# A change to a kernel

A Trainium2 kernel in raw Bass. Each change is traced through the code before it is run; then its result is given, and at the end why.

## The inputs

From the reference program:

~~~python
kernel_name = 'mk_xattn_ffn_d1_seqx_r4_5bc9c3'
~~~

The reference program's inputs, by name, type and shape:

~~~text
x: float32 [4, 512, 512]
ctx_2048: float32 [4, 512, 512]
L0_ffn_W1: float32 [2048, 512]
L0_ffn_W2: float32 [512, 2048]
L0_ffn_W3: float32 [2048, 512]
~~~

## The kernel

This version passes the check below. Parts that the changes do not touch are left out, as marked.

~~~python
from contextlib import ExitStack, contextmanager
import concourse.bass as bass
from concourse import mybir
F32 = mybir.dt.float32
F16 = mybir.dt.float16
I32 = mybir.dt.int32
ALU = mybir.AluOpType
ACT = mybir.ActivationFunctionType
AX_X = mybir.AxisListType.X
RMAX = bass.bass_isa.ReduceOp.max
P = 128
FP8_MAX = 448.0
ACT_EPS, W_EPS, LN_EPS = 1e-4, 1e-6, 1e-5
EXPONENT = 0x7F800000
ONE = 1 << 23
ROUNDER = 1.5 * 2.0 ** 20
LEAST_NORMAL = 2.0 ** -6
Z_SCALE = 2.0 ** 11
class Count:
    def __init__(self):
        self.base, self.n = 0, 0
    def next(self):
        self.n += 1
        return self.base + self.n
    @contextmanager
    def loop(self, index, trips, each):
        base, n = self.base, self.n
        self.base, self.n = base + index * each + n, 0
# ... lines 29 to 31 left out
def cols(t, start, n):
    return t[:, bass.ds(start, n)]
def blocks(ap):
    return ap.rearrange("p (k n) -> p k n", n=P)
def xattn_ffn(nc, x, ctx_w, w1, w2, w3, eye32_in, eye16_in, had_in, out):
    NB, S, D = x.shape
    H = w1.shape[0]
    KC = D // P
    TI = S // P
    HC = H // P
    assert D == 512 and S == 512 and KC == 4 and TI == 4 and HC == 16 and NB >= 3
    SLOTS = 4
    AHEAD = 5
    Q_FROM = 4
    NQ = 2 * TI
    W2_PER_CHUNK = 4
    G_FROM = 11
    PRODUCTS_AT = (4, 5, 7, 8)
    TURN_AT = 2
    UNIT_AT = (1, 2, 4, 5, 9, 10, 12, 13)
    x_rows = x.rearrange("b s d -> (b s) d")
    ctx_rows = ctx_w.rearrange("b s d -> (b s) d")
    out_rows = out.rearrange("b s d -> (b s) d")
    with ExitStack() as stack:
        def sb(name, shape, dt):
            return stack.enter_context(nc.sbuf_tensor(name, shape, dt))
        def sem(name):
            return stack.enter_context(nc.semaphore(name))
# ... lines 60 to 86 left out
        mv2 = sb("mv2", [P, TI, 2], F32)
        rs1 = sb("rs1", [P, TI], F32)
        rs2 = sb("rs2", [P, TI], F32)
# ... lines 90 to 111 left out
        ps_g = stack.enter_context(nc.psum_tensor("ps_g", [P, 2, 512], F32))
        ps_u = stack.enter_context(nc.psum_tensor("ps_u", [P, 2, 512], F32))
        ps_d = stack.enter_context(nc.psum_tensor("ps_d", [P, 2, 512], F32))
        ps_x = stack.enter_context(nc.psum_tensor("ps_x", [P, 2, 512], F32))
# ... lines 116 to 143 left out
        q_stored = sem("q_stored")
# ... lines 145 to 159 left out
        root_done = sem("root_done")
# ... lines 161 to 163 left out
        def alone(eng):
            eng.wait_ge(const_in, 48)
        def par(b):
            return b % 2
        def x_tile(b, i):
            return cols(x_sb, (par(b) * TI + i) * D, D)
        def d_bank(i):
            return ps_d[:].rearrange("p k n -> p (k n)")[:, bass.ds(i % 2 * 512, 512)]
        def gate_steps(eng, j0, j1, body, counter=None, each=0):
            trips = (j1 - j0) // 2
            if trips > 1:
                with eng.Fori(0, trips) as r, (counter or Count()).loop(r, trips, 2 * each):
                    for k in range(2):
                        body(j0 + k + r * 2, (j0 + k) % 2, k + r * 2)
            for j in range(j0 + 2 * trips if trips > 1 else j0, j1):
                body(j, j % 2, j - j0)
        def root_event(b, i):
            if isinstance(b, int) and b == 0:
                return 0 if i is None else 1
            return (b - 1) * (TI + 1) + 2 + (0 if i is None else i + 1)
        block = stack.enter_context(nc.Block())
        @block.sync
        def _(sp):
            def load_batch(b):
                for i in range(TI):
                    if not (isinstance(b, int) and b == 0):
                        sp.wait_ge(ctx_read, b * TI + i + 1 - TI)
                        alone(sp)
                        sp.wait_ge(ctx_in[i], b * 16)
# ... lines 193 to 203 left out
            def store_batch(b):
                for i in range(TI):
                    sp.wait_ge(out_ready, b * TI + (i + 1) + 2)
                    sp.dma_start(out_rows[bass.ds(b * S + i * P, P), :], x_tile(b, i)).then_inc(y_out[i], 16)
            def load_w2(dc, hq, wait):
                if wait:
                    sp.wait_ge(w2_turned, dc * 4 + hq - SLOTS + 1)
                    sp.wait_ge(sq_done, dc * 4 + hq - SLOTS + 1)
                sp.dma_start(ring[:, hq, :], w2[bass.ds(dc * P, P), hq * 512:(hq + 1) * 512]).then_inc(w_in[hq], 16)
            def load_w13(j, k, wait):
                for w, src in enumerate((w1, w3)):
                    slot = 2 * k + w
                    if wait:
                        sp.wait_ge(w13_turned, j * 2 + w - SLOTS + 1)
                    sp.dma_start(ring[:, slot, :], src[bass.ds(j * P, P), :]).then_inc(w_in[slot], 16)
            load_batch(0)
# ... lines 220 to 227 left out
            for j in range(2):
                for w in range(2):
                    sp.wait_ge(w2_turned, 4 * KC - SLOTS + 2 * j + w + 1)
                    sp.wait_ge(sq_done, 4 * KC - SLOTS + 2 * j + w + 1)
                load_w13(j, j, False)
            load_batch(1)
# ... lines 234 to 244 left out
        def _(pe):
            def turn_w2(t, hq):
                pe.wait_ge(w_in[hq], t // 4 * 16 + 16)
                if t > 0:
                    pe.wait_ge(w2_staged, t)
                for k in range(4):
                    last = nc.tensor.transpose(ps_d[:, 0, k * P:(k + 1) * P],
                                               ring[:, hq, k * P:(k + 1) * P], eye32[:])
                last.then_inc(w2_turned, 1)
            def mix_w2(t):
                pe.wait_ge(w2_staged, t + 1)
                if t > 0:
                    pe.wait_ge(w2_stored, t)
                nc.tensor.matmul(ps_d[:, 1, :], had[:], stage[:, t % 2, :],
                                 start=True, stop=True).then_inc(w2_mixed, 1)
            def turn_w13(j, k, first=False):
                for w in range(2):
                    pe.wait_ge(w_scaled, j * 2 + w + 1)
                    if first:
                        pe.wait_ge(w2_stored, HC)
                    else:
                        pe.wait_ge(w13_lo_done, j * 2 + (w - 1))
                    for c in range(KC):
                        last = nc.tensor.transpose(ps_d[:, w, c * P:(c + 1) * P],
                                                   ring[:, 2 * k + w, c * P:(c + 1) * P], eye32[:])
                    last.then_inc(w13_turned, 1)
            def turn_q(b, u, k, free):
                pe.wait_ge(q_done, b * NQ + u + 1)
                if free is not None:
                    pe.wait_ge(*free)
                for c in range(KC):
                    last = nc.tensor.transpose(ps_x[:, k, 0:D // 2].bitcast(F16)[:, c * P:(c + 1) * P],
                                               qb[:, k, c * P:(c + 1) * P], eye16[:])
                last.then_inc(q_turned, 1)
            def block_product(b, i, kb, bank):
                nc.tensor.matmul(bank, qt_x[:, kb, bass.ds(i * P, P)], qt_ctx[:, kb, :],
                                 start=True, stop=True).then_inc(g_ready, 1)
            def turn_z(b, i, free):
                pe.wait_ge(zlo_done, b * TI + i + 1)
                if free is not None:
                    pe.wait_ge(*free)
                for s in range(2):
                    for c in range(KC):
                        last = nc.tensor.transpose(ps_x[:, s, 0:D // 2].bitcast(F16)[:, c * P:(c + 1) * P],
                                                   z_hl[:, s, c * P:(c + 1) * P], eye16[:])
                last.then_inc(z_turned, 1)
            def project(bank, w, j, done):
                n = 0
                for c in range(KC):
                    for wt, zt in ((w13_hi, zt_hi), (w13_hi, zt_lo), (w13_lo, zt_hi)):
                        last = nc.tensor.matmul(bank, wt[:, w, c, bass.ds(j * P, P)], zt[:, c, :],
                                                start=n == 0, stop=n == 3 * KC - 1)
                        n += 1
                last.then_inc(done, 1)
            def gate_phase(b, weights, following):
                pe.wait_ge(zt_stored, b * TI + TI)
                alone(pe)
                def chunk(j, k, prep, unit, product):
                    pe.wait_ge(silu_done, b * HC + j + 1)
                    project(ps_g[:, k, :], 0, j, gate_ready)
                    if product is not None:
                        n, bank = product
                        pe.wait_ge(q_stored, (b + 1) * NQ + NQ - 1 + bank)
                        pe.wait_ge(g_used, (b + 1) * TI * KC + n - 1)
                        block_product(b + 1, 0, n, ps_x[:, bank, :])
                    pe.wait_ge(hid_done, b * HC + j + 1)
                    project(ps_u[:, k, :], 1, j, up_ready)
                    if unit is not None:
                        turn_q(b + 1, unit, k, (q_stored, (b + 1) * NQ + unit - 1))
                    if prep:
                        turn_w13(j + AHEAD, (k + AHEAD) % 2)
                f = following
                gate_steps(pe, 0, Q_FROM, lambda j, k, n: chunk(j, k, weights, None, None))
                gate_steps(pe, Q_FROM, G_FROM, lambda j, k, n: chunk(j, k, weights, n if f else None, None))
                if f:
                    chunk(G_FROM, G_FROM % 2, False, NQ - 1, (0, 0))
                    gate_steps(pe, G_FROM + 1, G_FROM + KC,
                               lambda j, k, n: chunk(j, k, False, None, (n + 1, (k + 1) % 2)))
                    chunk(HC - 1, (HC - 1) % 2, False, None, None)
                else:
                    gate_steps(pe, G_FROM, HC, lambda j, k, n: chunk(j, k, False, None, None))
            def down_phase(b, first, following):
                if first:
                    pe.wait_ge(w13_lo_done, 2 * HC)
                def tile(i, last_tile):
                    pe.wait_ge(out_ready, b * TI + i + 1)
                    n = 0
                    for c in range(HC):
                        pe.wait_ge(hlo_done, b * HC + (c + 1) + 2)
                        if first:
                            pe.wait_ge(w2_lo_done, c + 1)
                        for ht, s in ((h_hi, 0), (h_hi, 1), (h_lo, 0)):
                            last = nc.tensor.matmul(d_bank(i), ht[:, bass.ds(i * P + c * S, P)], w2r[:, c, s, :],
                                                    start=n == 0, stop=n == 3 * HC - 1)
                            n += 1
                        if following and c == TURN_AT:
                            turn_z(b + 1, i, None)
                        if following and not last_tile and c in PRODUCTS_AT:
                            kb = PRODUCTS_AT.index(c)
                            g = (b + 1) * TI * KC + i * KC + (KC + kb)
                            if kb < 2:
                                pe.wait_ge(zt_stored, (b + 1) * TI + i + 1)
                            else:
                                pe.wait_ge(g_used, g - 1)
                            block_product(b + 1, i + 1, kb, ps_x[:, kb % 2, :])
                    last.then_inc(down_ready, 1)
                with pe.Fori(0, TI - 1) as i:
                    tile(i, False)
                tile(TI - 1, True)
            pe.wait_ge(const_in, 48)
            for t in range(HC):
                turn_w2(t, t % 4)
                if t:
                    mix_w2(t - 1)
                if t in UNIT_AT:
                    u = UNIT_AT.index(t)
                    turn_q(0, u, u % 2, (q_stored, u - 1) if u >= 2 else None)
            mix_w2(HC - 1)
            pe.wait_ge(q_stored, NQ)
            def first_products(i):
                for kb in range(KC):
                    g = i * KC + kb
                    if g >= 4:
                        pe.wait_ge(g_used, g - 3)
                    block_product(0, i, kb, (ps_g if kb < 2 else ps_u)[:, kb % 2, :])
            first_products(0)
            for i in range(1, TI):
                first_products(i)
                turn_w13(i - 1, (i - 1) % 2, first=i == 1)
            for i in range(TI):
                turn_z(0, i, (zt_stored, i) if i else None)
            for j in range(TI - 1, AHEAD):
                turn_w13(j, j % 2)
            pe.wait_ge(g_used, TI * KC)
            gate_phase(0, True, True)
            down_phase(0, True, True)
            with pe.Fori(1, NB - 1) as b:
                gate_phase(b, False, True)
                down_phase(b, False, True)
            gate_phase(NB - 1, False, False)
            down_phase(NB - 1, False, False)
        @block.scalar
        def _(act):
            def store_q(b, u, k, dst, i):
                act.wait_ge(q_turned, b * NQ + u + 1)
                nc.scalar.copy(dst[:, :, bass.ds(i * P, P)],
                               blocks(ps_x[:, k, 0:D // 2].bitcast(F16))).then_inc(q_stored, 1)
            def split_w13(j):
                for w in range(2):
                    act.wait_ge(w13_turned, j * 2 + w + 1)
                    nc.scalar.copy(w13_hi[:, w, :, bass.ds(j * P, P)], blocks(ps_d[:, w, :])).then_inc(w13_hi_done, 1)
            def norm_w13(j, k):
                for w in range(2):
                    slot = 2 * k + w
                    act.wait_ge(w_in[slot], (KC + 1) * 16 + (j - k) * 8)
                    act.wait_ge(sq_done, j * 2 + (w + HC))
                    nc.scalar.activation(junk[:], ring[:, slot, :], ACT.Square,
                                         accum_out=cols(sq13, j * 2 + w, 1)).then_inc(sq_done, 1)
            def scale_w13(j, k):
                act.wait_ge(sc13_done, j + 1)
                for w in range(2):
                    tile = ring[:, 2 * k + w, :]
                    nc.scalar.mul(tile, tile, cols(sc13, j * 2 + w, 1)).then_inc(w_scaled, 1)
            def z_high(b, i, k):
                act.wait_ge(zn_done, b * TI + i + 1)
                if not (isinstance(b, int) and b == 0 and isinstance(i, int) and i == 0):
                    act.wait_ge(z_turned, b * TI + i)
                nc.scalar.mul(z_hl[:, 0, :], zb[:, k, :], Z_SCALE).then_inc(zhi_done, 1)
            def store_z(b, i):
                act.wait_ge(z_turned, b * TI + i + 1)
                for s, dst in enumerate((zt_hi, zt_lo)):
                    last = nc.scalar.copy(dst[:, :, bass.ds(i * P, P)], blocks(ps_x[:, s, 0:D // 2].bitcast(F16)))
                last.then_inc(zt_stored, 1)
            def gate_phase(b, weights, following):
                def chunk(j, k, prep, q):
                    s = (k + AHEAD + 1) % 2
                    act.wait_ge(gate_ready, b * HC + j + 1)
                    act.wait_ge(hlo_done, b * HC + j + 1)
                    nc.scalar.activation(hid[:, k, :], ps_g[:, k, :], ACT.Silu,
                                         scale=cols(silu_sc, j, 1)).then_inc(silu_done, 1)
                    if prep > 1:
                        norm_w13(j + (AHEAD + 1), s)
                    if following and isinstance(j, int) and j == HC - 1:
                        z_high(b + 1, 0, 0)
                    act.wait_ge(hid_done, b * HC + (j + 1) + 2)
                    nc.scalar.copy(cols(h_hi, j * S, S), hid[:, k, :]).then_inc(hhi_done, 1)
                    if q is not None:
                        u, dst, i = q
                        store_q(b + 1, u, k, dst, i)
                    if prep:
                        split_w13(j + AHEAD)
                    if prep > 1:
                        scale_w13(j + (AHEAD + 1), s)
                def w2_high(c, slot):
                    act.wait_ge(w2_scaled, c + 1)
                    nc.scalar.copy(w2r[:].rearrange("p c s n -> p (c s n)")[:, bass.ds(c * 2 * D, D)],
                                   ring[:, slot, :]).then_inc(w2_hi_done, 1)
                both, one = (2, 1) if weights else (0, 0)
                f = following
                def q_of(n):
                    return (n, qt_ctx, n) if f else None
                def q_of_x(n):
                    return (n + TI, qt_x, n) if f else None
                gate_steps(act, 0, Q_FROM, lambda j, k, n: chunk(j, k, both, None))
                gate_steps(act, Q_FROM, Q_FROM + TI, lambda j, k, n: chunk(j, k, both, q_of(n)))
                gate_steps(act, Q_FROM + TI, G_FROM - 1, lambda j, k, n: chunk(j, k, both, q_of_x(n)))
                chunk(G_FROM - 1, (G_FROM - 1) % 2, one, q_of_x(TI - 2))
                def product_chunk(j, k, n, q=None):
                    chunk(j, k, False, q)
                    if weights:
                        for c in range(W2_PER_CHUNK):
                            w2_high(n * W2_PER_CHUNK + c, c % SLOTS)
                product_chunk(G_FROM, G_FROM % 2, 0, q_of_x(TI - 1))
                gate_steps(act, G_FROM + 1, HC - 1, lambda j, k, n: product_chunk(j, k, n + 1))
                chunk(HC - 1, (HC - 1) % 2, False, None)
            def down_phase(b):
                with act.Fori(0, TI - 1) as i:
                    store_z(b + 1, i)
                    z_high(b + 1, i + 1, 0)
                store_z(b + 1, TI - 1)
            for t in range(HC):
                dc, hq = t // 4, t % 4
                act.wait_ge(w_in[hq], dc * 16 + 16)
                if t:
                    act.wait_ge(sq_done, t)
                nc.scalar.activation(junk[:], ring[:, hq, :], ACT.Square,
                                     accum_out=sq2[:, t:t + 1]).then_inc(sq_done, 1)
                act.wait_ge(w2_turned, t + 1)
                if t >= 2:
                    act.wait_ge(w2_mixed, t - 1)
                nc.scalar.copy(stage[:, t % 2, :], ps_d[:, 0, :]).then_inc(w2_staged, 1)
                if t:
                    s = t - 1
                    act.wait_ge(w2_mixed, s + 1)
                    nc.scalar.copy(w2_f32c[:, 4 * (s % 4):4 * (s % 4) + 4, (s // 4) * P:(s // 4 + 1) * P],
                                   blocks(ps_d[:, 1, :])).then_inc(w2_stored, 1)
                if t in UNIT_AT:
                    u = UNIT_AT.index(t)
                    store_q(0, u, u % 2, qt_ctx if u < TI else qt_x, u % TI)
            act.wait_ge(w2_mixed, HC)
            nc.scalar.copy(w2_f32c[:, HC - 4:HC, (KC - 1) * P:KC * P], blocks(ps_d[:, 1, :])).then_inc(w2_stored, 1)
            norm_w13(0, 0)
            def first_w13(j):
                scale_w13(j, j % 2)
                norm_w13(j + 1, (j + 1) % 2)
                split_w13(j)
            for j in range(TI - 1):
                first_w13(j)
            for i in range(TI):
                z_high(0, i, i % 2)
                store_z(0, i)
            for j in range(TI - 1, AHEAD):
                first_w13(j)
            scale_w13(AHEAD, AHEAD % 2)
            gate_phase(0, True, True)
            down_phase(0)
            with act.Fori(1, NB - 1) as b:
                gate_phase(b, False, True)
                down_phase(b)
            gate_phase(NB - 1, False, False)
        @block.gpsimd
        def _(pool):
            step = Count()
            def block_max(event, start, n):
                pool.wait_ge(camax_done, event + 1)
                alone(pool)
                nc.gpsimd.partition_all_reduce(cols(cmax, start, n), cols(camax, start, n), P, RMAX).then_inc(cmax_done, 1)
            def round_tile(b, u, k):
                pool.wait_ge(v_done, b * NQ + u + 1)
                nc.gpsimd.tensor_tensor(zb[:, k, :], zb[:, k, :], mb[:, k, :], ALU.add).then_inc(pool_step, 1)
                if not (isinstance(b, int) and b == 0 and u < 2):
                    pool.wait_ge(q_turned, b * NQ + u - 1)
                pool.wait_ge(pool_step, step.next())
                nc.gpsimd.tensor_tensor(qb[:, k, :], zb[:, k, :], mb[:, k, :], ALU.subtract).then_inc(q_done, 1)
            def butterfly(dc, n):
                stride, op = 1 << (n // 2), (ALU.add, ALU.subtract)[n % 2]
                a = w2_f32c[:, :, dc * P:(dc + 1) * P]
                src, dst = (a, fly[:]) if n // 2 % 2 == 0 else (fly[:], a)
                sv = src.rearrange("p (a t r) d -> p a t r d", t=2, r=stride)
                dv = dst.rearrange("p (a t r) d -> p a t r d", t=2, r=stride)
                if n == 0:
                    pool.wait_ge(w2_stored, 4 * dc + 4)
                    if dc:
                        pool.wait_ge(fly_done, dc)
                elif n % 2 == 0:
                    pool.wait_ge(pool_step, step.base + step.n)
                if stride == 1:
                    o, x0, x1 = dv[:, :, n % 2, 0, :], sv[:, :, 0, 0, :], sv[:, :, 1, 0, :]
                elif stride == 8:
                    o, x0, x1 = dv[:, 0, n % 2, :, :], sv[:, 0, 0, :, :], sv[:, 0, 1, :, :]
                else:
                    o, x0, x1 = dv[:, :, n % 2, :, :], sv[:, :, 0, :, :], sv[:, :, 1, :, :]
                last = nc.gpsimd.tensor_tensor(o, x0, x1, op)
                if n < 7:
                    last.then_inc(pool_step, 1)
                    step.next()
                else:
                    last.then_inc(fly_done, 1)
            def w2_scale(c):
                if c == 0:
                    pool.wait_ge(fly_done, KC)
                if c >= SLOTS:
                    pool.wait_ge(w2_lo_done, c - SLOTS + 1)
                nc.gpsimd.tensor_tensor(ring[:, c % SLOTS, :], cols(w2_f32, c * D, D),
                                        cols(rowmul, c, 1).broadcast_to([P, D]), ALU.mult).then_inc(w2_scaled, 1)
            def inverse_root(event, root):
                pool.wait_ge(var_done, event + 1)
                n = root.shape[1]
                nc.gpsimd.tensor_tensor(root, ve[:, 0:n], half[:, 0:n], ALU.pow).then_inc(root_done, 1)
            nc.gpsimd.memset(half[:], -0.5).then_inc(pool_step, 1)
            pool.wait_ge(pool_step, step.next())
            block_max(0, 0, KC)
            for i in range(1, TI):
                block_max(i, i * KC, KC)
                round_tile(0, i - 1, (i - 1) % 2)
            inverse_root(root_event(0, None), rs1[:])
            for u in range(TI - 1, NQ):
                round_tile(0, u, u % 2)
            for dc in range(2):
                for n in range(8):
                    butterfly(dc, n)
            inverse_root(root_event(0, 0), rs2[:])
            for n in range(8):
                butterfly(2, n)
            block_max(TI, 0, TI * KC)
            for n in range(8):
                butterfly(3, n)
            inverse_root(root_event(1, None), rs1[:])
            for u in range(NQ):
                round_tile(1, u, u % 2)
            pool.wait_ge(peaks_done, 1)
            nc.gpsimd.partition_all_reduce(gpeaks[:], peaks[:], P, RMAX).then_inc(gpeaks_done, 1)
            pool.wait_ge(rowmul_done, 1)
            pool.wait_ge(w13_turned, 2 * HC)
            for c in range(HC):
                w2_scale(c)
            for i in range(TI):
                inverse_root(root_event(1, i), rs2[:, 0:1])
            with pool.Fori(2, NB) as b:
                block_max(b + (TI - 1), 0, TI * KC)
                inverse_root(root_event(b, None), rs1[:])
                with step.loop(b - 2, NB - 2, NQ), pool.Fori(0, NQ // 2) as r, step.loop(r, NQ // 2, 2):
                    for k in range(2):
                        round_tile(b, r * 2 + k, k)
                for i in range(TI):
                    inverse_root(root_event(b, i), rs2[:, 0:1])
        @block.vector
        def _(dve):
            step = Count()
            def variance(var):
                nc.vector.tensor_scalar(ve[:, 0:var.shape[1]], var, LN_EPS, None, ALU.add).then_inc(var_done, 1)
            def row_stats(src, mv):
                alone(dve)
                nc.vector.bn_stats(bn[:], src).then_inc(dve_step, 1)
                dve.wait_ge(dve_step, step.next())
                alone(dve)
                nc.vector.bn_aggr(mv, bn[:]).then_inc(dve_step, 1)
                dve.wait_ge(dve_step, step.next())
                alone(dve)
            def x_stats(b, tiles):
                for i in tiles:
                    dve.wait_ge(x_in[i], b * 16 + 16)
                    row_stats(x_tile(b, i), mv1[:, i, :])
            def context_max(tiles):
                a, n = tiles.start, len(tiles)
                nc.vector.tensor_reduce(cols(camax, a * KC, n * KC),
                                        cols(ctx_sb, a * D, n * D).rearrange("p (k n) -> p k n", n=P), AX_X, ALU.max,
                                        apply_absolute_value=True).then_inc(camax_done, 1)
            def inverse_scales(peak, eps, safe, inverse, scales):
                nc.vector.tensor_scalar(safe, peak, eps, None, ALU.max).then_inc(dve_step, 1)
                dve.wait_ge(dve_step, step.next())
                nc.vector.reciprocal(inverse, safe).then_inc(dve_step, 1)
                nc.vector.tensor_scalar(scales, safe, 1.0 / FP8_MAX, None, ALU.mult).then_inc(dve_step, 1)
                step.next()
                dve.wait_ge(dve_step, step.next())
                nc.vector.tensor_scalar(inverse, inverse, FP8_MAX, None, ALU.mult).then_inc(dve_step, 1)
                dve.wait_ge(dve_step, step.next())
            def context_scales(event, start, n):
                dve.wait_ge(cmax_done, event + 1)
                c = cols(cmax, start, n)
                inverse_scales(c, W_EPS, cols(camax, start, n), c, cols(sw, start, n))
            def scale_and_rounders(src, inverse, k, done, reached):
                z = zb[:, k, :]
                nc.vector.tensor_tensor(blocks(z), blocks(src), inverse.unsqueeze(2).broadcast_to([P, KC, P]),
                                        ALU.mult).then_inc(done, 1)
                dve.wait_ge(done, reached())
                nc.vector.tensor_scalar(mb[:, k, :].bitcast(I32), z.bitcast(I32), EXPONENT, None,
                                        ALU.bitwise_and).then_inc(dve_step, 1)
                dve.wait_ge(dve_step, step.next())
                nc.vector.tensor_scalar(mb[:, k, :], mb[:, k, :], LEAST_NORMAL, ROUNDER, ALU.max,
                                        ALU.mult).then_inc(v_done, 1)
            def buffers_free(b, u):
                dve.wait_ge(q_done, b * NQ + u - 1)
            def quantise_context(b, i, k):
                scale_and_rounders(cols(ctx_sb, i * D, D), cols(cmax, i * KC, KC), k, ctx_read, lambda: b * TI + i + 1)
            def normalise_tokens(b, i, k):
                nc.vector.tensor_scalar(zb[:, k, :], x_tile(b, i), mv1[:, i, 0:1], rs1[:, i:i + 1], ALU.subtract,
                                        ALU.mult).then_inc(dve_step, 1)
                dve.wait_ge(dve_step, step.next())
                nc.vector.tensor_reduce(xamax[:], blocks(zb[:, k, :]), AX_X, ALU.max,
                                        apply_absolute_value=True).then_inc(dve_step, 1)
                step.next()
            def quantise_tokens(i, k):
                dve.wait_ge(dve_step, step.base + step.n)
                inverse_scales(xamax[:], ACT_EPS, safe[:], rq[:], cols(sx, i * KC, KC))
                scale_and_rounders(zb[:, k, :], rq[:], k, dve_step, step.next)
            def block_scales():
                shape = [P, TI, KC, TI]
                a = sx[:].rearrange("p (i k) -> p i k", i=TI).unsqueeze(3).broadcast_to(shape)
                w = sw[:].rearrange("p (n k) -> p k n", n=TI).unsqueeze(1).broadcast_to(shape)
                nc.vector.tensor_tensor(coef[:].rearrange("p (i k n) -> p i k n", i=TI, k=KC), a, w,
                                        ALU.mult).then_inc(dve_step, 1)
                dve.wait_ge(dve_step, step.next())
                alone(dve)
            def add_product(b, i, kb, bank):
                g = (b * TI + i) * KC + kb
                dve.wait_ge(g_ready, g + 1)
                if not isinstance(g, int) or g > 0:
                    dve.wait_ge(g_used, g)
                for nb in range(TI):
                    y = cols(x_sb, (par(b) * TI + i) * D + nb * P, P)
                    last = nc.vector.scalar_tensor_tensor(
                        out=y, in0=bank[:, nb * P:(nb + 1) * P], scalar=cols(coef, (i * KC + kb) * TI + nb, 1),
                        in1=y, op0=ALU.mult, op1=ALU.add)
                last.then_inc(g_used, 1)
            def y_stats(b, i, mv):
                dve.wait_ge(g_used, (b * TI + i) * KC + KC)
                row_stats(x_tile(b, i), mv)
            def normalise(b, i, k, mv, root, free):
                if free is not None:
                    dve.wait_ge(zlo_done, free)
                nc.vector.tensor_scalar(zb[:, k, :], x_tile(b, i), mv, root, ALU.subtract,
                                        ALU.mult).then_inc(zn_done, 1)
            def z_low(b, i, k):
                dve.wait_ge(zhi_done, b * TI + i + 1)
                dve.wait_ge(zn_done, b * TI + i + 1)
                nc.vector.scalar_tensor_tensor(out=z_hl[:, 1, :], in0=zb[:, k, :], scalar=Z_SCALE, in1=z_hl[:, 0, :],
                                               op0=ALU.mult, op1=ALU.subtract).then_inc(zlo_done, 1)
            def bits(dst, src, n, m, done):
                nc.vector.tensor_scalar(dst.bitcast(I32), src.bitcast(I32), float(n), float(m), ALU.mult,
                                        ALU.add).then_inc(done, 1)
            def scales_w13(j):
                dve.wait_ge(sq_done, j * 2 + (2 + HC))
                t = cols(tb13, j * 2, 2)
                nc.vector.tensor_scalar(t.bitcast(I32), cols(sq13, j * 2, 2).bitcast(I32), 24, 23,
                                        ALU.logical_shift_right, ALU.logical_shift_left).then_inc(dve_step, 1)
                dve.wait_ge(dve_step, step.next())
                bits(cols(silu_sc, j, 1), cols(tb13, j * 2, 1), 1, 39 * ONE, dve_step)
                bits(cols(hid_sc, j, 1), cols(tb13, j * 2, 1), -1, 169 * ONE, dve_step)
                step.next()
                step.next()
                bits(cols(sc13, j * 2, 2), t, -1, 204 * ONE, sc13_done)
            def low_w13(j):
                for w in range(2):
                    dve.wait_ge(w13_hi_done, j * 2 + w + 1)
                    at = (slice(None), w, slice(None), bass.ds(j * P, P))
                    nc.vector.tensor_tensor(w13_lo[at], blocks(ps_d[:, w, :]), w13_hi[at],
                                            ALU.subtract).then_inc(w13_lo_done, 1)
# ... lines 703 to 707 left out
            def hidden_low(b, j, k):
                dve.wait_ge(hhi_done, b * HC + j + 1)
                nc.vector.tensor_tensor(cols(h_lo, j * S, S), hid[:, k, :], cols(h_hi, j * S, S),
                                        ALU.subtract).then_inc(hlo_done, 1)
            def w2_low(c, slot):
                dve.wait_ge(w2_hi_done, c + 1)
                flat = w2r[:].rearrange("p c s n -> p (c s n)")
                nc.vector.tensor_tensor(flat[:, bass.ds(c * 2 * D + D, D)], ring[:, slot, :],
                                        flat[:, bass.ds(c * 2 * D, D)], ALU.subtract).then_inc(w2_lo_done, 1)
            def weight_scales():
                dve.wait_ge(w_scaled, 2 * HC)
                bits(sc13[:], tb13[:], 1, 50 * ONE, dve_step)
                dve.wait_ge(dve_step, step.next())
                pair = sc13[:].rearrange("p (j w) -> p w j", w=2)
                nc.vector.tensor_tensor(rowmul[:], pair[:, 0, :], pair[:, 1, :], ALU.mult).then_inc(dve_step, 1)
                dve.wait_ge(dve_step, step.next())
                dve.wait_ge(sq_done, HC)
                nc.vector.tensor_reduce(peaks[:, 0:1], sq2[:], AX_X, ALU.max).then_inc(dve_step, 1)
                dve.wait_ge(dve_step, step.next())
                nc.vector.tensor_reduce(peaks[:, 1:2], rowmul[:], AX_X, ALU.max).then_inc(peaks_done, 1)
                dve.wait_ge(gpeaks_done, 1)
                nc.vector.tensor_scalar(gs[:, 0:1].bitcast(I32), gpeaks[:, 0:1].bitcast(I32), 24, 23,
                                        ALU.logical_shift_right, ALU.logical_shift_left).then_inc(dve_step, 1)
                dve.wait_ge(dve_step, step.next())
                bits(gs[:, 1:2], gs[:, 0:1], -1, 198 * ONE, dve_step)
                bits(gs[:, 2:3], gs[:, 0:1], 1, 50 * ONE, dve_step)
                bits(gs[:, 3:4], gpeaks[:, 1:2], -1, 254 * ONE, dve_step)
                step.next()
                step.next()
                dve.wait_ge(dve_step, step.next())
                nc.vector.tensor_scalar(rowmul[:], rowmul[:], gs[:, 3:4], gs[:, 1:2], ALU.mult,
                                        ALU.mult).then_inc(rowmul_done, 1)
                nc.vector.tensor_scalar(outmul[:], gpeaks[:, 1:2], 2.0 ** 30 / float(H) ** 0.5, gs[:, 2:3], ALU.mult,
                                        ALU.mult).then_inc(dve_step, 1)
                dve.wait_ge(dve_step, step.next())
            def gate_phase(b, weights, following):
                def chunk(j, k, prep, ahead, between, after):
                    ahead()
                    if prep:
                        low_w13(j + (AHEAD - 1))
                    hidden(b, j, k)
                    if prep > 1:
                        scales_w13(j + (AHEAD + 1))
                    between()
                    hidden_low(b, j, k)
                    after()
                def nothing():
                    pass
                both, one = (2, 1) if weights else (0, 0)
                p = 3 * weights
                q0 = Q_FROM - 1
                if not following:
                    gate_steps(dve, 0, HC, lambda j, k, n: chunk(j, k, 0, nothing, nothing, nothing))
                    return
                for i in range(TI):
                    dve.wait_ge(ctx_in[i], b * 16 + 32)
                context_max(range(TI))
                chunk(0, 0, both, nothing, nothing, nothing)
                context_scales(b + TI, 0, TI * KC)
                chunk(1, 1, both, nothing, nothing, lambda: x_stats(b + 1, (0, 1)))
                chunk(2, 0, both, nothing, nothing, lambda: x_stats(b + 1, (2, 3)))
                variance(mv1[:, :, 1])
                def context_unit(j, k, n):
                    def unit():
                        buffers_free(b + 1, n)
                        quantise_context(b + 1, n, (k + 1) % 2)
                    chunk(j, k, both, unit, nothing, nothing)
                gate_steps(dve, q0, q0 + TI, context_unit, step, p + 1)
                dve.wait_ge(root_done, root_event(b + 1, None) + 1)
                alone(dve)
                def token_start(i):
                    buffers_free(b + 1, TI + i)
                    normalise_tokens(b + 1, i, i % 2)
                token_start(0)
                for i in range(TI):
                    chunk(q0 + TI + i, (q0 + i) % 2, both if i < TI - 1 else one, lambda: quantise_tokens(i, i % 2),
                          (lambda: token_start(i + 1)) if i < TI - 1 else nothing, nothing)
                block_scales()
                if weights:
                    low_w13(HC - 1)
                    weight_scales()
                def product_chunk(j, k, n):
                    def convert():
                        for c in range(W2_PER_CHUNK):
                            w2_low(n * W2_PER_CHUNK + c, c % SLOTS)
                    chunk(j, k, 0, lambda: add_product(b + 1, 0, n, ps_x[:, (k + 1) % 2, :]), nothing,
                          convert if weights else nothing)
                gate_steps(dve, G_FROM, G_FROM + KC, product_chunk)
                y_stats(b + 1, 0, mv2[:, 0, :])
                variance(mv2[:, 0, 1:2])
                dve.wait_ge(root_done, root_event(b + 1, 0) + 1)
                normalise(b + 1, 0, 0, mv2[:, 0, 0:1], rs2[:, 0:1], (b + 1) * TI)
                chunk(HC - 1, (HC - 1) % 2, 0, nothing, lambda: z_low(b + 1, 0, 0), nothing)
            def down_phase(b, following):
                def z_of(i):
                    dve.wait_ge(root_done, root_event(b + 1, i) + 1)
                    normalise(b + 1, i, 0, mv2[:, 0, 0:1], rs2[:, 0:1], (b + 1) * TI + i)
                    z_low(b + 1, i, 0)
                def store(i):
                    dve.wait_ge(down_ready, b * TI + i + 1)
                    y = x_tile(b, i)
                    nc.vector.scalar_tensor_tensor(out=y, in0=d_bank(i), scalar=outmul[:, 0:1], in1=y,
                                                   op0=ALU.mult, op1=ALU.add).then_inc(out_ready, 1)
                with dve.Fori(0, TI - 1) as i, step.loop(i, TI - 1, 2 * following):
                    if following:
                        for kb in range(KC):
                            add_product(b + 1, i + 1, kb, ps_x[:, kb % 2, :])
                        y_stats(b + 1, i + 1, mv2[:, 0, :])
                        variance(mv2[:, 0, 1:2])
                        z_of(i + 1)
                    store(i)
                store(TI - 1)
# ... lines 820 to 823 left out
            for i in range(TI):
# ... lines 825 to 831 left out
                if i == TI - 2:
                    x_stats(0, range(TI))
                    variance(mv1[:, :, 1])
            dve.wait_ge(root_done, root_event(0, None) + 1)
            for i in range(TI):
                buffers_free(0, TI + i)
                normalise_tokens(0, i, i % 2)
                quantise_tokens(i, i % 2)
            block_scales()
            for i in range(TI):
                for kb in range(KC):
                    add_product(0, i, kb, (ps_g if kb < 2 else ps_u)[:, kb % 2, :])
                scales_w13(i)
                if i:
                    low_w13(i - 1)
                y_stats(0, i, mv2[:, i, :])
            variance(mv2[:, :, 1])
            dve.wait_ge(root_done, root_event(0, 0) + 1)
            for i in range(TI):
                normalise(0, i, i % 2, mv2[:, i, 0:1], rs2[:, i:i + 1], i - 1 if i > 1 else None)
                z_low(0, i, i % 2)
            for j in range(TI - 1, AHEAD):
                scales_w13(j + 1)
                if j < AHEAD - 1:
                    low_w13(j)
            gate_phase(0, True, True)
            down_phase(0, True)
            with dve.Fori(1, NB - 1) as b:
                with step.loop(b - 1, NB - 2, 4 + TI * 2 + TI * 1 + TI * 8 + 1 + TI * 2):
                    gate_phase(b, False, True)
                    down_phase(b, True)
            gate_phase(NB - 1, False, False)
            down_phase(NB - 1, False)
_INS = ["x", "ctx_2048", "L0_ffn_W1", "L0_ffn_W2", "L0_ffn_W3"]
def kernel(**inputs):
# ... lines 867 to 879 left out
    for name, a in [(n, _np.ascontiguousarray(inputs[n])) for n in _INS] + list(consts.items()):
        arrays[f"in_{name}_dram"] = a
        aps[name] = nc.dram_tensor(f"in_{name}_dram", a.shape, _mybir.dt.from_np(a.dtype), kind="ExternalInput").ap()
    shape = inputs["x"].shape
    out = nc.dram_tensor("out_0_dram", shape, _mybir.dt.float32, kind="ExternalOutput").ap()
# ... lines 885 to 889 left out
~~~

## The check

Each version is built for the chip and then run in the instruction-level simulator with its race detector on. The run must end, and the outputs must be finite and agree with the reference within bounds. A version can fail by a data race, a semaphore race, a deadlock, NaN or inf, wrong values, a read of memory that it has not written, or a refusal by the build. The simulator fills memory that was never written with NaN and refuses most reads of bytes that still belong to an earlier tile.

## Change 1, to the kernel above

~~~diff
--- before.py
+++ after.py
@@ -41,10 +41,11 @@
     HC = H // P
     assert D == 512 and S == 512 and KC == 4 and TI == 4 and HC == 16 and NB >= 3
     SLOTS = 4
-    AHEAD = 5
+    AHEAD = 4
     Q_FROM = 4
     NQ = 2 * TI
-    W2_PER_CHUNK = 4
+    FLY_ROOTS, FLY_MAX, FLY_X, FLY_UNITS = (3, 3, 3, 2), 3, 6, (1, 1, 1, 1, 2, 2, 2, 2)
+    W2_SPLIT = (3, 4, 3, 6)
     G_FROM = 11
     PRODUCTS_AT = (4, 5, 7, 8)
     TURN_AT = 2
@@ -178,9 +179,7 @@
             for j in range(j0 + 2 * trips if trips > 1 else j0, j1):
                 body(j, j % 2, j - j0)
         def root_event(b, i):
-            if isinstance(b, int) and b == 0:
-                return 0 if i is None else 1
-            return (b - 1) * (TI + 1) + 2 + (0 if i is None else i + 1)
+            return b * (TI + 1) + (0 if i is None else i + 1)
         block = stack.enter_context(nc.Block())
         @block.sync
         def _(sp):
@@ -317,7 +316,7 @@
                 gate_steps(pe, 0, Q_FROM, lambda j, k, n: chunk(j, k, weights, None, None))
                 gate_steps(pe, Q_FROM, G_FROM, lambda j, k, n: chunk(j, k, weights, n if f else None, None))
                 if f:
-                    chunk(G_FROM, G_FROM % 2, False, NQ - 1, (0, 0))
+                    chunk(G_FROM, G_FROM % 2, weights, NQ - 1, (0, 0))
                     gate_steps(pe, G_FROM + 1, G_FROM + KC,
                                lambda j, k, n: chunk(j, k, False, None, (n + 1, (k + 1) % 2)))
                     chunk(HC - 1, (HC - 1) % 2, False, None, None)
@@ -352,29 +351,32 @@
                     tile(i, False)
                 tile(TI - 1, True)
             pe.wait_ge(const_in, 48)
-            for t in range(HC):
+            def step_w2(t):
                 turn_w2(t, t % 4)
                 if t:
                     mix_w2(t - 1)
-                if t in UNIT_AT:
-                    u = UNIT_AT.index(t)
-                    turn_q(0, u, u % 2, (q_stored, u - 1) if u >= 2 else None)
-            mix_w2(HC - 1)
-            pe.wait_ge(q_stored, NQ)
             def first_products(i):
                 for kb in range(KC):
                     g = i * KC + kb
                     if g >= 4:
                         pe.wait_ge(g_used, g - 3)
                     block_product(0, i, kb, (ps_g if kb < 2 else ps_u)[:, kb % 2, :])
+            for t in range(HC - 2):
+                step_w2(t)
+                if t in UNIT_AT:
+                    u = UNIT_AT.index(t)
+                    turn_q(0, u, u % 2, (q_stored, u - 1) if u >= 2 else None)
+            pe.wait_ge(q_stored, NQ)
             first_products(0)
-            for i in range(1, TI):
-                first_products(i)
-                turn_w13(i - 1, (i - 1) % 2, first=i == 1)
+            step_w2(HC - 2)
+            first_products(1)
+            step_w2(HC - 1)
+            mix_w2(HC - 1)
             for i in range(TI):
                 turn_z(0, i, (zt_stored, i) if i else None)
-            for j in range(TI - 1, AHEAD):
-                turn_w13(j, j % 2)
+                if i + 2 < TI:
+                    first_products(i + 2)
+                turn_w13(i, i % 2, first=i == 0)
             pe.wait_ge(g_used, TI * KC)
             gate_phase(0, True, True)
             down_phase(0, True, True)
@@ -416,7 +418,7 @@
                     last = nc.scalar.copy(dst[:, :, bass.ds(i * P, P)], blocks(ps_x[:, s, 0:D // 2].bitcast(F16)))
                 last.then_inc(zt_stored, 1)
             def gate_phase(b, weights, following):
-                def chunk(j, k, prep, q):
+                def chunk(j, k, prep, q, z0=False):
                     s = (k + AHEAD + 1) % 2
                     act.wait_ge(gate_ready, b * HC + j + 1)
                     act.wait_ge(hlo_done, b * HC + j + 1)
@@ -424,7 +426,7 @@
                                          scale=cols(silu_sc, j, 1)).then_inc(silu_done, 1)
                     if prep > 1:
                         norm_w13(j + (AHEAD + 1), s)
-                    if following and isinstance(j, int) and j == HC - 1:
+                    if z0:
                         z_high(b + 1, 0, 0)
                     act.wait_ge(hid_done, b * HC + (j + 1) + 2)
                     nc.scalar.copy(cols(h_hi, j * S, S), hid[:, k, :]).then_inc(hhi_done, 1)
@@ -448,15 +450,18 @@
                 gate_steps(act, 0, Q_FROM, lambda j, k, n: chunk(j, k, both, None))
                 gate_steps(act, Q_FROM, Q_FROM + TI, lambda j, k, n: chunk(j, k, both, q_of(n)))
                 gate_steps(act, Q_FROM + TI, G_FROM - 1, lambda j, k, n: chunk(j, k, both, q_of_x(n)))
-                chunk(G_FROM - 1, (G_FROM - 1) % 2, one, q_of_x(TI - 2))
-                def product_chunk(j, k, n, q=None):
-                    chunk(j, k, False, q)
-                    if weights:
-                        for c in range(W2_PER_CHUNK):
-                            w2_high(n * W2_PER_CHUNK + c, c % SLOTS)
-                product_chunk(G_FROM, G_FROM % 2, 0, q_of_x(TI - 1))
-                gate_steps(act, G_FROM + 1, HC - 1, lambda j, k, n: product_chunk(j, k, n + 1))
-                chunk(HC - 1, (HC - 1) % 2, False, None)
+                chunk(G_FROM - 1, (G_FROM - 1) % 2, both, q_of_x(TI - 2))
+                chunk(G_FROM, G_FROM % 2, one, q_of_x(TI - 1))
+                if weights:
+                    done = 0
+                    for j, count in enumerate(W2_SPLIT, G_FROM + 1):
+                        chunk(j, j % 2, False, None, z0=j == HC - 1)
+                        for c in range(done, done + count):
+                            w2_high(c, c % SLOTS)
+                        done += count
+                else:
+                    gate_steps(act, G_FROM + 1, HC - 1, lambda j, k, n: chunk(j, k, False, None))
+                    chunk(HC - 1, (HC - 1) % 2, False, None, z0=following)
             def down_phase(b):
                 with act.Fori(0, TI - 1) as i:
                     store_z(b + 1, i)
@@ -484,18 +489,15 @@
             act.wait_ge(w2_mixed, HC)
             nc.scalar.copy(w2_f32c[:, HC - 4:HC, (KC - 1) * P:KC * P], blocks(ps_d[:, 1, :])).then_inc(w2_stored, 1)
             norm_w13(0, 0)
-            def first_w13(j):
-                scale_w13(j, j % 2)
-                norm_w13(j + 1, (j + 1) % 2)
-                split_w13(j)
-            for j in range(TI - 1):
-                first_w13(j)
+            scale_w13(0, 0)
+            norm_w13(1, 1)
             for i in range(TI):
                 z_high(0, i, i % 2)
                 store_z(0, i)
-            for j in range(TI - 1, AHEAD):
-                first_w13(j)
-            scale_w13(AHEAD, AHEAD % 2)
+                split_w13(i)
+                scale_w13(i + 1, (i + 1) % 2)
+                if i + 2 <= AHEAD:
+                    norm_w13(i + 2, i % 2)
             gate_phase(0, True, True)
             down_phase(0)
             with act.Fori(1, NB - 1) as b:
@@ -560,18 +562,22 @@
             inverse_root(root_event(0, None), rs1[:])
             for u in range(TI - 1, NQ):
                 round_tile(0, u, u % 2)
-            for dc in range(2):
-                for n in range(8):
-                    butterfly(dc, n)
-            inverse_root(root_event(0, 0), rs2[:])
-            for n in range(8):
-                butterfly(2, n)
+            flown = iter(range(8 * KC))
+            def butterflies(count):
+                for _ in range(count):
+                    m = next(flown)
+                    butterfly(m // 8, m % 8)
+            for i, count in enumerate(FLY_ROOTS):
+                butterflies(count)
+                inverse_root(root_event(0, i), rs2[:, i:i + 1])
+            butterflies(FLY_MAX)
             block_max(TI, 0, TI * KC)
-            for n in range(8):
-                butterfly(3, n)
+            butterflies(FLY_X)
             inverse_root(root_event(1, None), rs1[:])
             for u in range(NQ):
                 round_tile(1, u, u % 2)
+                butterflies(FLY_UNITS[u])
+            assert next(flown, None) is None
             pool.wait_ge(peaks_done, 1)
             nc.gpsimd.partition_all_reduce(gpeaks[:], peaks[:], P, RMAX).then_inc(gpeaks_done, 1)
             pool.wait_ge(rowmul_done, 1)
@@ -780,24 +786,31 @@
                     normalise_tokens(b + 1, i, i % 2)
                 token_start(0)
                 for i in range(TI):
-                    chunk(q0 + TI + i, (q0 + i) % 2, both if i < TI - 1 else one, lambda: quantise_tokens(i, i % 2),
+                    chunk(q0 + TI + i, (q0 + i) % 2, both, lambda: quantise_tokens(i, i % 2),
                           (lambda: token_start(i + 1)) if i < TI - 1 else nothing, nothing)
                 block_scales()
+                def product_chunk(j, k, n, prep=0):
+                    chunk(j, k, prep, lambda: add_product(b + 1, 0, n, ps_x[:, (k + 1) % 2, :]), nothing, nothing)
+                def split_w2(c0, c1):
+                    for c in range(c0, c1):
+                        w2_low(c, c % SLOTS)
+                done = 0
                 if weights:
-                    low_w13(HC - 1)
+                    product_chunk(G_FROM, G_FROM % 2, 0, one)
                     weight_scales()
-                def product_chunk(j, k, n):
-                    def convert():
-                        for c in range(W2_PER_CHUNK):
-                            w2_low(n * W2_PER_CHUNK + c, c % SLOTS)
-                    chunk(j, k, 0, lambda: add_product(b + 1, 0, n, ps_x[:, (k + 1) % 2, :]), nothing,
-                          convert if weights else nothing)
-                gate_steps(dve, G_FROM, G_FROM + KC, product_chunk)
+                    for n in range(1, KC):
+                        product_chunk(G_FROM + n, (G_FROM + n) % 2, n, one if n == 1 else 0)
+                        split_w2(done, done + W2_SPLIT[n - 1])
+                        done += W2_SPLIT[n - 1]
+                else:
+                    gate_steps(dve, G_FROM, G_FROM + KC, product_chunk)
                 y_stats(b + 1, 0, mv2[:, 0, :])
                 variance(mv2[:, 0, 1:2])
                 dve.wait_ge(root_done, root_event(b + 1, 0) + 1)
                 normalise(b + 1, 0, 0, mv2[:, 0, 0:1], rs2[:, 0:1], (b + 1) * TI)
                 chunk(HC - 1, (HC - 1) % 2, 0, nothing, lambda: z_low(b + 1, 0, 0), nothing)
+                if weights:
+                    split_w2(done, HC)
             def down_phase(b, following):
                 def z_of(i):
                     dve.wait_ge(root_done, root_event(b + 1, i) + 1)
@@ -838,22 +851,25 @@
                 normalise_tokens(0, i, i % 2)
                 quantise_tokens(i, i % 2)
             block_scales()
+            def first_z(i):
+                dve.wait_ge(root_done, root_event(0, i) + 1)
+                normalise(0, i, i % 2, mv2[:, i, 0:1], rs2[:, i:i + 1], i - 1 if i > 1 else None)
             for i in range(TI):
                 for kb in range(KC):
                     add_product(0, i, kb, (ps_g if kb < 2 else ps_u)[:, kb % 2, :])
+                    if i and kb == 1:
+                        first_z(i - 1)
+                if i:
+                    z_low(0, i - 1, (i - 1) % 2)
+                y_stats(0, i, mv2[:, i, :])
+                variance(mv2[:, i, 1:2])
                 scales_w13(i)
-                if i:
-                    low_w13(i - 1)
-                y_stats(0, i, mv2[:, i, :])
-            variance(mv2[:, :, 1])
-            dve.wait_ge(root_done, root_event(0, 0) + 1)
-            for i in range(TI):
-                normalise(0, i, i % 2, mv2[:, i, 0:1], rs2[:, i:i + 1], i - 1 if i > 1 else None)
-                z_low(0, i, i % 2)
-            for j in range(TI - 1, AHEAD):
-                scales_w13(j + 1)
-                if j < AHEAD - 1:
-                    low_w13(j)
+                if i > 1:
+                    low_w13(i - 2)
+            first_z(TI - 1)
+            z_low(0, TI - 1, (TI - 1) % 2)
+            low_w13(AHEAD - 2)
+            scales_w13(AHEAD)
             gate_phase(0, True, True)
             down_phase(0, True)
             with dve.Fori(1, NB - 1) as b:
~~~

### Trace

1. Hunks in diff order.
- Constants: `AHEAD` 5→4; new `FLY_ROOTS`, `FLY_MAX`, `FLY_X`, `FLY_UNITS`, `W2_SPLIT = (3, 4, 3, 6)`; `W2_PER_CHUNK` goes.
- `root_event`: five events per batch, batch 0 included; alters the `root_done` targets.
- PE gate phase: chunk 11 also turns W1/W3 (`ps_d`, `w13_turned`).
- PE prologue: products, z turns and w13 turns interleaved (`ps_d`, `ps_g`, `ps_u`, `ps_x`).
- ACT gate phase: `z0` flag; chunk 10 gets `both`, chunk 11 `one`; `w2_high` spread over chunks 12 to 15.
- ACT prologue: z and w13 work interleaved.
- Pool: butterflies spread between roots, block max and rounding (`w2_f32c`, `fly`, `pool_step`).
- DVE gate phase: `low_w13` moves later; `split_w2` after chunks 12 to 15.
- DVE prologue: `first_z` per tile, `variance` on one column, `ve` and `rs2` per tile.

2. Does `AHEAD = 4` still cover all 16 weight blocks? PE turns 0..3 in the prologue and j+4 for j=0..11, so 4..15. ACT norms 0..4 in the prologue and j+5 for j=0..10, so 5..15; it splits 0..3, then 4..14, and chunk 11 splits 15. DVE scales 0..4, then 5..15; it lows 0..2, then j+3 for j=0..12, so 3..15. Slot parity: `s = (k + AHEAD + 1) % 2` is the parity of j+5. Coverage is complete.

3. Can `turn_w13(15)` at PE chunk 11 find its bank still in use? It waits `w13_lo_done` 29 and 30, which `low_w13(14)` supplies. That is called by DVE `product_chunk(G_FROM, ..., one)`, before `weight_scales`. Its own predecessor, `split_w13(14)`, is in ACT chunk 10. No cycle here.

4. Do the root counts agree? Batch 0 makes events 0 (rs1) and 1..4 (rs2 columns), five increments. Event (1, None) is 5 and (1, 0) is 6. Pool calls `inverse_root(root_event(0, i), ...)` four times, each after `var_done` i+2; DVE calls `variance` once for mv1 and once per tile. `ve` is rewritten for tile i+1 only after `first_z(i)` has waited `root_done` i+2. The counts match.

5. Prologue on PE: does the interleaving close on itself? After t=13, `q_stored` 8 is supplied by ACT at t=13. `first_products(1)` waits `g_used` 1..4, which DVE gives at i=0 before it reaches `scales_w13(0)`. Then `turn_w2(15)` and `mix_w2(15)` release ACT's `norm_w13(0, 0)`, hence `scales_w13(0)`.
Middle trip, i=1: `turn_z(0, 1)` needs `zlo_done` 2, from DVE i=2; its adds g=8..11 have products from `first_products(2)`, issued in PE trip 0. `turn_w13(1)` needs `w13_lo_done` 1 and 2 from `low_w13(0)` at DVE i=2, whose `scales_w13(2)` needs the `norm_w13(2, 0)` of ACT trip 0.
Last trip: `turn_w13(3)` needs lows 5 and 6, from `low_w13(AHEAD - 2)`; ACT's `scale_w13(4, 0)` needs `scales_w13(AHEAD)`. It runs through, as far as the printed lines show; parts of `load_batch` and the SP tail are left out.

6. Butterfly count: 3+3+3+2 = 11, +3 = 14, +6 = 20, and `FLY_UNITS` adds 12, giving 32. The assertion holds. Increments and waits on `pool_step` stay total-valued: an even `n` above 0 waits for every step counted so far, and so does `round_tile`.
Now the last two butterflies, (3,6) and (3,7), follow the last rounding, so nothing waits for the `pool_step` of (3,6). Is its output safe for `w2_scale`, which waits `fly_done` 4? The Trainium skill (GPSIMD Engine Reference) states that core k begins the next instruction once its share of the previous is finished, and that an instruction completes when all eight cores are done. Completion of (3,7) therefore covers (3,6).

7. Pool chain at the end of gate phase 0. `peaks_done` comes from `weight_scales` after DVE chunk 11; `w_scaled` 32 is reached in ACT chunk 10; `w13_turned` 32 comes from PE chunk 11. Pool then enters `for c in range(HC): w2_scale(c)`, and only after that whole loop comes `inverse_root(root_event(1, i), rs2[:, 0:1])`. This order is untouched by the diff.

8. Question: can `w2_scale` run to c=15 before DVE needs that root? The gate is `if c >= SLOTS: pool.wait_ge(w2_lo_done, c - SLOTS + 1)`.
- c=4 needs 1, c=13 needs 10, c=14 needs 11, c=15 needs 12.
- DVE supplies `split_w2` after chunks 12, 13 and 14: 3, 7, then 10 in total.
- ACT's matching `w2_high` calls, 0..9, follow its chunks 12 to 14, so these ten can complete.
- Pool passes c=13 and waits at c=14 for `w2_lo_done` 11.

9. What does DVE do next? After the n=3 trip it runs `y_stats`, `variance`, then `dve.wait_ge(root_done, root_event(b + 1, 0) + 1)`: b=0 gives event 6, value 7. So far `root_done` is five for batch 0 plus one for (1, None), which is 6. The seventh increment is the `inverse_root` behind Pool's unfinished loop.
The remaining lows come from `split_w2(done, HC)`, that is c=10..15, placed after chunk 15 and so after this wait on the same engine. Pool waits for DVE's low 10 (count 11); DVE waits for Pool's root.

10. Can another engine break the cycle? `w2_lo_done` is printed only in `w2_low`, on DVE, and `root_done` only in `inverse_root`, on Pool. ACT cannot help: in chunk 15 `z_high(b + 1, 0, 0)` waits `zn_done`, produced after DVE's blocked wait. The removed DVE code made four lows per product chunk over chunks 11 to 14, so all 16 were finished before the root wait; the new split leaves six behind it, while the four ring slots let Pool run only four ahead of the lows.

11. Forecast. The prologue, the root numbers and the butterfly order hold on the printed lines. The finding of steps 8 and 9 depends on no timing: in gate phase 0, every schedule that gets there stops with Pool at c=14 (`w2_lo_done` 10 of 11) and DVE at `root_done` 6 of 7. A deadlock is expected, before any output comparison.

Verdict before the run: it deadlocks (chance of passing: 3 in 100).

### Result

The version deadlocked.

~~~text
DeadlockException: Deadlock detected!
simulate(): machine quiescent with 27 timeline(s) still parked — deadlock:
  core 0 I-1483: parked on SemWait { wait: SyncWait { sync_type: semaphore, id: 123, ant_name: Some("zlo_done"), wait_mode: sem_ge_reg, wait_value: None, wait_reg: Some("PE_tmp_1480") }, receive_overhead_ns: 29 }
  core 0 I-204: parked on SemWait { wait: SyncWait { sync_type: semaphore, id: 124, ant_name: Some("out_ready"), wait_mode: sem_ge_imm, wait_value: Some(3), wait_reg: None }, receive_overhead_ns: 0 }
  core 0 I-4429: parked on SemWait { wait: SyncWait { sync_type: semaphore, id: 122, ant_name: Some("zn_done"), wait_mode: sem_ge_imm, wait_value: Some(5), wait_reg: None }, receive_overhead_ns: 4 }
  core 0 I-5085: parked on SemWait { wait: SyncWait { sync_type: semaphore, id: 132, ant_name: Some("w2_lo_done"), wait_mode: sem_ge_imm, wait_value: Some(11), wait_reg: None }, receive_overhead_ns: 35 }
[cut]
~~~

## Trying a fix

Steps 8 to 10 found this. The message's `w2_lo_done` 11 is Pool's `w2_scale(14)`; `zn_done` 5 is `z_high(1, 0, 0)`, behind DVE's root wait, whose own entry is not in the cut message. Pool must issue event 6 before c=14, after the scales for ten lows.

~~~diff
--- before.py
+++ after.py
@@ -584,6 +584,8 @@
             pool.wait_ge(w13_turned, 2 * HC)
             for c in range(HC):
+                if c == sum(W2_SPLIT[:-1]) + SLOTS:
+                    inverse_root(root_event(1, 0), rs2[:, 0:1])
                 w2_scale(c)
-            for i in range(TI):
+            for i in range(1, TI):
                 inverse_root(root_event(1, i), rs2[:, 0:1])
             with pool.Fori(2, NB) as b:
~~~

Scales 0 to 13 need only ten lows. DVE then gives `var_done` 7, Pool gives `root_done` 7, and chunk 15 lets ACT and DVE finish c=10 to 15, which frees `w2_scale(14)`. Event order and all counts stay the same, and `ve` is rewritten only after the root wait. The risk left is a race or a count in the down phase or later batches, hidden so far, or in left-out buffer sharing; the printed waits look complete. Chance of passing: 87 in 100.

The patched version passed the check.

The run confirms that issuing event (1, 0) before `w2_scale(14)` breaks the cycle, and that in the simulator the down phase and later batches showed no second fault (the patched version was not run on a chip). This cures the fault: Pool's new place needs only lows already made, `W2_SPLIT` is kept, and the root is only moved earlier, ahead of scales 14 and 15. Any place after `w2_scale(9)` and before `w2_scale(14)` would also do.

## Why change 1 failed

The deciding rule is the code's own: each engine's stream is in order, so two waits deadlock when each stands in front of the increment that the other needs. The Trainium skill (Debugging Trainium Hangs) lists an unsatisfiable set of semaphore waits as a cause of hangs, so a chip would hang too. Before the change the lines were protected by `convert`, which finished every low ahead of the root wait.

The trace in hindsight. The forecast was right, by the real cause: steps 8 and 9 decided it.

Step 6 is false in "nothing waits for the `pool_step` of (3,6)": `step.loop(b - 2, NB - 2, NQ)` carries the count into its base, so `round_tile` from batch 2 on waits for totals that include it. Before `w2_scale`, no wait does.

Step 10 is loosely worded in "`w2_lo_done` is printed only in `w2_low`": `w2_scale` and the PE `down_phase` wait on it too, and DVE waits on `root_done`. The increments are confined as claimed, and the argument needs no more.

Step 5 leans on left-out load lines; the message, with waits in gate phase 0 and beyond, shows the prologue completing, and the patched version settles its other doubts in the simulator.

To carry over. When work that frees the slots of a bounded ring is moved behind a wait on another engine, count how far the ring's producer gets with what remains in front of that wait, and check that the awaited signal does not come from behind the point where the producer stops.
